# A change to a kernel

A Trainium2 kernel in raw Bass for eight cores. Each change is traced through the code before it is run; then its result is given, and at the end why.

## The inputs

From the reference program:

~~~python
kernel_name = 'mk_prb_d1_jaxref_1024_1ae2ae'
def setup_inputs(seed: int = 0):
    np.random.seed(seed)
    _w = jnp.asarray
    def _L0_attn_setup():
        import jax, jax.numpy as jnp
        import numpy as np
        D_MODEL = 1024
        NUM_HEADS = 16
        D_K = D_MODEL // NUM_HEADS
        key = jax.random.key(seed)
        ks = jax.random.split(key, 9)
        B, S = (2, 2048)
        s = 1.0 / np.sqrt(D_MODEL)
        x = jax.random.normal(ks[0], (B, S, D_MODEL), dtype=jnp.float32)
        wq = jax.random.normal(ks[1], (D_MODEL, D_MODEL), dtype=jnp.float32) * s
        wk = jax.random.normal(ks[2], (D_MODEL, D_MODEL), dtype=jnp.float32) * s
        wv = jax.random.normal(ks[3], (D_MODEL, D_MODEL), dtype=jnp.float32) * s
        wo = jax.random.normal(ks[4], (D_MODEL, D_MODEL), dtype=jnp.float32) * s
        bq = jax.random.normal(ks[5], (D_MODEL,), dtype=jnp.float32) * 0.01
        bk = jax.random.normal(ks[6], (D_MODEL,), dtype=jnp.float32) * 0.01
        bv = jax.random.normal(ks[7], (D_MODEL,), dtype=jnp.float32) * 0.01
        bo = jax.random.normal(ks[8], (D_MODEL,), dtype=jnp.float32) * 0.01
        return {'x': x, 'wq': wq, 'bq': bq, 'wk': wk, 'bk': bk, 'wv': wv, 'bv': bv, 'wo': wo, 'bo': bo}
    _L0_attn_in = _L0_attn_setup()
    def _L0_ffn_setup():
        import jax, jax.numpy as jnp
        import numpy as np
        CAPACITY_FACTOR = 0.5
        key = jax.random.key(seed)
        ks = jax.random.split(key, 5)
        B, S, D, F = (4, 4096, 1024, 4096)
        scale_in = 1.0 / np.sqrt(D)
        scale_ff = 1.0 / np.sqrt(F)
        return {'hidden_states': jax.random.normal(ks[0], (B, S, D), dtype=jnp.float32), 'w_router': jax.random.normal(ks[1], (D,), dtype=jnp.float32) * scale_in, 'W1': jax.random.normal(ks[2], (D, F), dtype=jnp.float32) * scale_in, 'b1': jnp.zeros((F,), dtype=jnp.float32), 'W2': jax.random.normal(ks[3], (F, D), dtype=jnp.float32) * scale_ff, 'b2': jnp.zeros((D,), dtype=jnp.float32)}
    _L0_ffn_in = _L0_ffn_setup()
    _d = {
        "L0_attn_x": _L0_attn_in["x"],
        "L0_attn_wq": _L0_attn_in["wq"],
        "L0_attn_bq": _L0_attn_in["bq"],
        "L0_attn_wk": _L0_attn_in["wk"],
        "L0_attn_bk": _L0_attn_in["bk"],
        "L0_attn_wv": _L0_attn_in["wv"],
        "L0_attn_bv": _L0_attn_in["bv"],
        "L0_attn_wo": _L0_attn_in["wo"],
        "L0_attn_bo": _L0_attn_in["bo"],
        "L0_ffn_w_router": _L0_ffn_in["w_router"],
        "L0_ffn_W1": _L0_ffn_in["W1"],
        "L0_ffn_b1": _L0_ffn_in["b1"],
        "L0_ffn_W2": _L0_ffn_in["W2"],
        "L0_ffn_b2": _L0_ffn_in["b2"],
    }
    _x0 = _d["L0_attn_x"]
    _d["L0_attn_x"] = jax.random.normal(jax.random.fold_in(jax.random.key(seed), 1), (32, 2048, 1024), dtype=_x0.dtype)
    del _x0
    return _d
~~~

## The kernel

This version passes the check below. Parts that the changes do not touch are left out, as marked.

~~~python
import contextlib
import numpy as np
import ml_dtypes
import concourse.bass as bass
from concourse.bass import IndirectOffsetOnAxis as IOA
import concourse.mybir as mybir
from concourse.bass_utils import run_bass_kernel_spmd
F32 = mybir.dt.float32
BF16 = mybir.dt.bfloat16
U32 = mybir.dt.uint32
AF = mybir.ActivationFunctionType
ALU = mybir.AluOpType
# ... lines 13 to 18 left out
    def up(self, event=None, n=1):
        self.count += n
        if event is not None:
            self.values[self.name, event] = self.count
        return self.handle, n
    def at(self, event):
        if self.counting:
            return self.handle, 1
        return self.handle, self.values[self.name, event]
    def name_now(self, event):
        self.values[self.name, event] = self.count
    def now(self):
        return self.handle, self.count
PAIRS = 8
CHUNKS = 4
STEPS = 8
ROWSTEPS = PAIRS * CHUNKS * STEPS
W1SLOTS = 8
TOKSLOTS = 3
WQSLOTS = 4
RING = 4
COST = {"q": 8, "k": 8, "v": 8, "o": 8, "f1": 8, "f2": 8, "ot": 2, "gt": 2, "xt": 2, "fl": 0, "p7": 1, "o7": 1}
def row_projections(r, p):
    return [(w, r, p, n) for w in ("q", "k", "v") for n in range(4)]
def first_projections(r):
    units = [("xt", r, t) for t in range(8)]
    for n in range(4):
        units += [("q", r, 0, n), ("k", r, 0, n), ("v", r, 0, n)]
# ... lines 47 to 52 stand in the diff
    for i, mt in enumerate(tiles):
        if i + 1 < len(tiles):
            units.append(("ot", r, tiles[i + 1]))
        units += [("o", r, mt, 0), ("o", r, mt, 1)]
    return units
def feed_forward(r, ahead):
    head = ahead[-4:]
    units = ahead[:-4]
    for m in range(4):
        units += head[m:m + 1] + [("gt", r, m)]
    for ch in range(2):
        units += [("f1", r, ch, f) for f in range(32)]
        units += [("fl", r, ch, 0), ("fl", r, ch, 1)]
        if ch == 0:
            units += [("gt", r, m) for m in range(4, 7)]
        for s in range(8):
            units += [("f2", r, ch, s, i) for i in range(4)]
            if ch == 0 and s == 0:
                units.append(("gt", r, 7))
    return units
class Plan:
    def __init__(self, R):
# ... lines 75 to 83 stand in the diff
            self.step[u] = self.N
        self.order = self.before + [u for f in self.fill for u in f] + self.after
# ... lines 86 to 96 stand in the diff
            return self.first_ffn(r) if unit[2] < 4 else 0
        if kind == "fl" and unit[3] == 1:
            return self.step[("fl", r, unit[2], 0)] + 1
        if kind == "f2":
            return self.step[("f1", r, unit[2], 31)] + 2
        return 0
    def rows_stored(self, r, mt):
        if r == self.R - 1 and mt >= 8:
            return r * ROWSTEPS + 192 + 8 * (mt // 4 + 1)
        return r * ROWSTEPS + 224 + 8 * (mt // 4 + 1)
    def place_row(self, r):
# ... lines 108 to 119 left out
        for l in range(ROWSTEPS):
# ... lines 121 to 124 left out
            while True:
# ... lines 126 to 140 left out
                if cost > 0 and credit < cost / 2 and not (queue is part and l % 32 >= 28) and l < ROWSTEPS - 1:
                    break
                unit = queue.pop(0)
                self.fill[g].append(unit)
                self.step[unit] = g
                credit -= cost
                left -= cost
        assert not stream and not any(quota)
    def banks(self):
# ... lines 150 to 156 stand in the diff
            else:
                self.turn[u] = len(self.turns)
                self.turns.append(u)
# ... lines 160 to 168 stand in the diff
        pool = [[] for _ in range(N + 1)]
        vec = [[] for _ in range(N + 1)]
        act = [[] for _ in range(N + 1)]
        def put(plan, s, *task):
            plan[min(max(s, 0), N)].append(task)
        for n, u in enumerate(self.token_tiles):
            if n < 16:
                continue
            s = step[self.token_tiles[n - TOKSLOTS]]
            if u[0] == "ot":
                put(sp, max(s, self.rows_stored(u[1], u[2]) + 1), "tok", n)
            elif u[0] == "xt":
                put(sp, max(s, self.ln_step(u[1], u[2]) + 5), "tok", n)
            else:
                put(pool, max(s, self.rank_step(u[1], 15) + 6), "gather", n)
        for r in range(R):
# ... lines 185 to 191 stand in the diff
                for s8 in range(8):
                    i = (2 * r + ch) * 8 + s8
                    s = step[self.f2_unit(i - 2)] if i >= 2 else 78 + i
                    put(sp, s, "w2", i)
            put(sp, step[("f1", r, 1, 31)], "wo", r)
        for n in range(R * PAIRS * 3):
            if n >= WQSLOTS:
                put(sp, step[self.wq_units(n - WQSLOTS)], "wq", n)
            if n % 3 == 2 and n >= 6:
                put(sp, step[self.wq_units(n - 6)], "bv", n // 3)
        for g in range(0, N - 2 * STEPS, STEPS):
            put(sp, g + STEPS, "ostage", g // STEPS)
        for r in range(R):
# ... lines 205 to 209 left out
            if r + 1 < R:
                for t in range(16):
                    a = self.ln_step(r + 1, t)
                    put(sp, a - 4, "x", r + 1, t)
                    put(vec, a, "stats", r + 1, t)
                    put(pool, a, "pow", r + 1, t)
                    put(vec, a + 1, "norm", r + 1, t)
                    put(vec, a + 2, "xn", r + 1, t)
                    put(pool, a + 3, "base", r + 1, t)
                    put(sp, a + 3, "xnst", r + 1, t)
                    put(sp, a + 4, "basest", r + 1, t)
                a = self.ln_step(r + 1, 15)
                put(act, a + 3, "gate", r + 1)
# ... lines 223 to 229 stand in the diff
            k1 = self.rank_step(r, 15)
            put(sp, k1 + 2, "combld", r)
            put(vec, k1 + 5, "index", r)
            for ch in range(2):
                g = step[("f2", r, ch, 7, 3)]
                for i in range(4):
# ... lines 236 to 247 stand in the diff
            put(pool, step[self.wq_units(n - WQSLOTS)] - 10, "cvwq", n)
        for n in range(4):
            put(pool, 140 + 4 * n, "cvwq", n)
# ... lines 251 to 253 left out
        rank = {"pow": 0, "gather": 1, "scatter": 1, "oadd": 2, "oadd7": 3, "comb": 3, "cvw1": 4, "cvwq": 4, "cvw2": 4, "cvwo": 4, "base": 5,
                "tok": 0, "w1": 1, "w2": 1, "wq": 1, "bv": 1, "wo": 1, "bo": 1, "x": 2, "ostage": 3, "scst": 2, "scld": 2, "combld": 2, "xnst": 4, "basest": 4}
        for tasks in sp + pool:
            tasks.sort(key=lambda t: rank[t[0]])
        self.sp, self.pool, self.vec, self.act = sp, pool, vec, act
    def f1_unit(self, i):
        return ("f1", i // 64, i // 32 % 2, i % 32)
    def f2_unit(self, i):
        return ("f2", i // 16, i // 8 % 2, i % 8, 3)
    def wq_units(self, n):
        return (("q", "k", "v")[n % 3], n // 24, n // 3 % 8, 3)
def build_program(S, D, F, R):
    values = {}
    plan = Plan(R)
    _write_program(S, D, F, R, plan, values, True)
    return _write_program(S, D, F, R, plan, values, False)
def _write_program(S, D, F, R, plan, values, counting):
    ST = S // 128
    DT = D // 128
    FT = F // 128
    SEL = S // 2
    NMS = SEL // 128
    N = plan.N
# ... lines 277 to 279 left out
        return nc.dram_tensor(name, shape, dt, kind="ExternalInput").ap()
    def scratch(name, shape, dt):
        return nc.dram_tensor(name, shape, dt, kind="Internal").ap()
# ... lines 283 to 295 left out
    id_h = din("ident", [128, 128], BF16)
    lt_h = din("lower", [128, 128])
    tok_h = din("tokens", [128, ST])
# ... lines 299 to 305 left out
    combd = scratch("combd", [S, 2], F32)
    out_rows = out_hbm.rearrange("r s d -> (r s) d")
    def signal(name):
# ... lines 309 to 315 stand in the diff
    BASE0, XN0 = signals("BASE0", 2), signal("XN0")
    TOK, GATH = signals("TOK", TOKSLOTS), signals("GATH", TOKSLOTS)
    WQ0, WQL, BVL = signals("WQ0", WQSLOTS), signals("WQL", WQSLOTS), signals("BVL", 2)
    W1L, W2L = signals("W1L", W1SLOTS), signals("W2L", 2)
    WOL, BOL = signal("WOL"), signal("BOL")
    OSTG = signals("OSTG", 2)
    OADD, OADD7, SCAT = signals("OADD", 2), signal("OADD7"), signals("SCAT", 4)
    SCST, SCLD, COMBW, COMBR = signal("SCST"), signal("SCLD"), signal("COMBW"), signal("COMBR")
    FILL, SCORE, VALUE, END = signal("FILL"), signal("SCORE"), signal("VALUE"), signal("END")
    ACT, VEC, POOL = signal("ACT"), signal("VEC"), signal("POOL")
    def sb(name, shape, dt=F32):
        return est.enter_context(nc.sbuf_tensor(name, shape, dt))
    bq_sb, bk_sb, b1_sb = sb("bq_sb", [128, DT]), sb("bk_sb", [128, DT]), sb("b1_sb", [128, FT])
    hb1 = sb("hb1", [128, FT])
    b2_sb, wr_sb = sb("b2_sb", [128, D]), sb("wr_sb", [128, D])
# ... lines 331 to 341 stand in the diff
    rka, rkb, rkc = sb("rka", [128, ST]), sb("rkb", [128, ST]), sb("rkc", [128, ST])
    rk_u = sb("rk_u", [128, ST], U32)
    comb_sb = sb("comb_sb", [128, ST, 2])
    comb2 = sb("comb2", [128, 2, NMS, 2])
    idxu = sb("idxu", [128, 2, NMS], U32)
    rec = sb("rec", [128, 2, 4])
    wq_sb = sb("wq_sb", [128, WQSLOTS, DT, 128], BF16)
    xn_T = sb("xn_T", [128, DT, S], BF16)
    q_sb, k_sb = sb("q_sb", [128, 2, S], BF16), sb("k_sb", [128, 2, S], BF16)
    v_sb = sb("v_sb", [128, 2, ST, 2, 66], BF16)
    attn = sb("attn", [128, 2, 2, 2, 512], BF16)
    ostg = sb("ostg", [128, 2, 4, 128], BF16)
    with nc.sbuf_tensor("xn0", [128, ST, D], BF16) as xn0:
# ... lines 355 to 359 left out
    with nc.sbuf_tensor("s16", [2 * ST, 128], F32) as s16:
        pass
    xnb = sb("xnb", [128, 2, D], BF16)
    tok = sb("tok", [128, TOKSLOTS, D], BF16)
    xng_T = sb("xng_T", [128, DT, 512], BF16)
    with nc.sbuf_tensor("x0", [128, ST, D], F32) as x0:
        pass
    with contextlib.ExitStack() as es:
        bo_sb = es.enter_context(nc.sbuf_tensor("bo_sb", [128, D], F32))
        oT = es.enter_context(nc.sbuf_tensor("oT", [128, 2, DT, 128], BF16))
# ... lines 370 to 375 left out
    ps_s = [est.enter_context(nc.psum_tensor(f"ps_s{k}", [128, 1024], F32)) for k in range(2)]
    ps_v = est.enter_context(nc.psum_tensor("ps_v", [128, 2, 512], F32))
    with contextlib.ExitStack() as es:
        ps_t = [es.enter_context(nc.psum_tensor(f"ps_t{k}", [128, DT, 128], BF16)) for k in range(2)]
    ps_f = [est.enter_context(nc.psum_tensor(f"ps_f{k}", [128, 512], F32)) for k in range(2)]
    def step_of(g):
        return g // ROWSTEPS, g // 32 % PAIRS, g // STEPS % CHUNKS, g % STEPS
    def x_tile(r, t):
        return x0[:, t, :] if r == 0 else xst[:, t % 2, :]
    def landed_x(r, t):
        return X0[t].at((r, t)) if r == 0 else XLD[t % 2].at((r, t))
    def stored_base(r, t):
        return BASE0[t // 8].at("all") if r == 0 else BASEST[t % 2].at((r, t))
    def wq_index(r, p, w):
        return (r * PAIRS + p) * 3 + w
    conversions = [("wq", n) for n in range(4, 6)]
    for tasks in plan.pool:
# ... lines 393 to 398 stand in the diff
        if q == 2:
            return [ps_v[:, 0, :], ps_v[:, 1, :]]
        return [ps_f[(len(plan.turns) + n) % 2][:, :] for n in range(2)]
    def end_tile(q):
        return (gy, gs)[q % 2][:, q // 2 * 2:q // 2 * 2 + 2, :].rearrange("p a c -> p (a c)")
    def weights_there(w):
# ... lines 405 to 411 stand in the diff
        def load_wq(n):
            eng.wait_ge(*FILL.at(plan.wq_units(n - WQSLOTS)))
            eng.wait_ge(*converted("wq", n % 24))
# ... lines 415 to 421 stand in the diff
            if kind == "tok":
                n = t[1]
                u = plan.token_tiles[n]
                eng.wait_ge(*FILL.at(plan.token_tiles[n - TOKSLOTS]))
                if u[0] == "ot":
                    eng.wait_ge(*OSTG[u[2] // 4 % 2].at(plan.rows_stored(u[1], u[2]) // STEPS - 1))
                    src = od[u[1] % 2]
                else:
                    eng.wait_ge(*XNST[u[2] % 2].at((u[1], u[2])))
                    src = xnd[u[1] % 2]
                eng.dma_start(out=tok[:, n % TOKSLOTS, :], in_=src[u[2] * 128:(u[2] + 1) * 128, :]).then_inc(*TOK[n % TOKSLOTS].up(n, 16))
            elif kind == "w1":
                i = t[1]
                f = i % 32
                if i >= W1SLOTS:
                    eng.wait_ge(*FILL.at(plan.f1_unit(i - W1SLOTS)))
                if i < W1SLOTS:
                    eng.wait_ge(*XN0.at("all"))
                elif i % 64 < W1SLOTS:
                    eng.wait_ge(*FILL.at(("o", i // 64 - 1, 15, 1)))
                eng.wait_ge(*converted("w1", f // 2))
                eng.dma_start(out=w1_sb[:, i % W1SLOTS].rearrange("p k m -> p (k m)"), in_=w1d[f]).then_inc(*W1L[i % W1SLOTS].up(i, 16))
            elif kind == "w2":
                i = t[1]
                if i >= 2:
                    eng.wait_ge(*FILL.at(plan.f2_unit(i - 2)))
                else:
                    eng.wait_ge(*BASE0[1].at("all"))
# ... lines 450 to 455 left out
            elif kind == "wo":
                r = t[1]
                eng.wait_ge(*FILL.at(("f1", r, 1, 31)))
                eng.wait_ge(*converted("wo", 0))
                eng.dma_start(out=w1_sb[:, :, :, :].rearrange("p k a b -> p (k a b)"), in_=wod).then_inc(*WOL.up(r, 16))
            elif kind == "bo":
                r = t[1]
                eng.wait_ge(*FILL.at(("f2", r, 1, 7, 3)))
                eng.dma_start(out=bo_sb[:, :], in_=bo_h).then_inc(*BOL.up(r, 16))
            elif kind == "x":
# ... lines 466 to 468 left out
                elif r > 1:
                    eng.wait_ge(*BASEST[k % 2].at((r - 1, ST - 2 + k)))
                eng.dma_start(out=xst[:, k % 2, :], in_=x_hbm[r, k * 128:(k + 1) * 128, :]).then_inc(*XLD[k % 2].up((r, k), 16))
            elif kind == "xnst":
                r, k = t[1], t[2]
                eng.wait_ge(*VEC.at(("xn", r, k)))
                if k == 0 and r > 1:
                    eng.wait_ge(*FILL.at(("gt", r - 2, NMS - 1)))
                eng.dma_start(out=xnd[r % 2][k * 128:(k + 1) * 128, :], in_=xnb[:, k % 2, :]).then_inc(*XNST[k % 2].up((r, k), 16))
                XNST[k % 2].name_now(("row", r))
            elif kind == "basest":
                r, k = t[1], t[2]
                eng.wait_ge(*POOL.at(("base", r, k)))
                if r == 0:
                    eng.dma_start(out=out_hbm[r, k * 128:(k + 1) * 128, :], in_=x0[:, k, :]).then_inc(*BASE0[k // 8].up("all", 16))
# ... lines 484 to 486 left out
            elif kind == "ostage":
                b = t[1]
                r, p, c, _ = step_of(b * STEPS)
                eng.wait_ge(*VEC.at(("norm", b)))
                if r > 1 and p == 0 and c < 2:
                    eng.wait_ge(*FILL.at(("ot", r - 2, ST - 1)))
                eng.dma_start(out=od[r % 2, c * 512:(c + 1) * 512, p * 128:(p + 1) * 128].rearrange("(q p) d -> p q d", p=128), in_=ostg[:, b % 2]).then_inc(*OSTG[b % 2].up(b, 16))
            elif kind == "scst":
# ... lines 495 to 498 left out
                eng.dma_start(out=scd[0].rearrange("(t p) -> t p", p=128), in_=s16[r % 2 * ST:(r % 2 + 1) * ST, :]).then_inc(*SCST.up(r, 16))
            elif kind == "scld":
                r = t[1]
                eng.wait_ge(*SCST.at(r))
                if r == 0:
                    eng.wait_ge(*BASE0[0].at("all"))
                else:
                    eng.wait_ge(*FILL.at(("f2", r - 1, 1, 7, 3)))
                eng.dma_start(out=sB[:, :], in_=scd[0].partition_broadcast(128)).then_inc(*SCLD.up(r, 16))
            elif kind == "combld":
                r = t[1]
                eng.wait_ge(*COMBW.at(r))
                if r > 1:
# ... lines 512 to 521 stand in the diff
        for dst, src in ((wr_sb, wr_h), (b2_sb, b2_h), (lt_sb, lt_h)):
            eng.dma_start(out=dst[:, :], in_=src).then_inc(*LATE.up("all", 16))
        eng.dma_start(out=comb_sb[:, :, 0:1], in_=tok_h.unsqueeze(2), allow_slow_non_contiguous=True).then_inc(*LATE.up("all", 16))
        load_bv(1)
        for t in range(ST):
            eng.wait_ge(*ACT.at(("xn0", t)))
            eng.dma_start(out=xnd[0][t * 128:(t + 1) * 128, :], in_=xn0[:, t, :]).then_inc(*XN0.up("all", 16))
        for g in range(N + 1):
            for t in plan.sp[g]:
                task(t)
        for sem in BASEST:
            eng.wait_ge(*sem.at(("row", R - 1)))
        for sem in SCAT:
            eng.wait_ge(*sem.at((R - 1, 1)))
        for mt in (6, 7):
            eng.wait_ge(*OADD[mt % 2].at((R - 1, mt)))
        eng.wait_ge(*OADD7.at("all"))
        for sem in BASE0:
            eng.wait_ge(*sem.at("all"))
    def pool_program(eng):
        done = [0]
        def convert(name, out, in_):
            k = done[0]
            done[0] += 1
# ... lines 546 to 554 stand in the diff
                power(t[1], t[2])
            elif kind == "base":
                r, k = t[1], t[2]
                eng.wait_ge(*VEC.at(("dot", r, k)))
                if r == 0:
                    eng.wait_ge(*ACT.at(("xn0", k)))
                eng.tensor_scalar(x_tile(r, k), x_tile(r, k), r1p[:, k:k + 1], nmr[:, k:k + 1], ALU.mult, ALU.add).then_inc(*POOL.up(("base", r, k)))
            elif kind == "gather":
                n = t[1]
                _, r, m = plan.token_tiles[n]
                eng.wait_ge(*VEC.at(("index", r)))
                eng.wait_ge(*FILL.at(plan.token_tiles[n - TOKSLOTS]))
                if r == 0:
                    eng.wait_ge(*XN0.at("all"))
# ... lines 569 to 574 left out
            elif kind == "scatter":
# ... lines 576 to 580 left out
                eng.indirect_dma_start(
                    out=out_rows, out_offset=IOA(idxu[:, r % 2, m:m + 1], 0), in_=y_sb[:, m % 4, :], in_offset=None,
                    compute_op=ALU.add, element_offset=r * S * D).then_inc(*SCAT[m % 4].up((r, m // 4), 16))
            elif kind == "oadd":
# ... lines 585 to 589 left out
                eng.dma_start(out=out_hbm[r, mt * 128:(mt + 1) * 128, :], in_=ost[:, mt % 2, :], accum_op=ALU.add).then_inc(*OADD[mt % 2].up((r, mt), 16))
            elif kind == "oadd7":
# ... lines 592 to 594 left out
                eng.dma_start(out=out_hbm[r, mt * 128:(mt + 1) * 128, :], in_=y_sb[:, mt % 4, :], accum_op=ALU.add).then_inc(*OADD7.up("all", 16))
# ... lines 596 to 605 left out
                convert(("wq", t[1]), wqkvd[t[1]], wqkv_h[t[1]])
            elif kind == "cvw2":
                convert(("w2", t[1]), w2d[t[1]], w2_h[t[1]])
            elif kind == "cvwo":
# ... lines 610 to 617 stand in the diff
        for g in range(N + 1):
            for t in plan.pool[g]:
                task(t)
        for q in range(4):
            mt = 12 + q
            eng.wait_ge(*(VEC if q % 2 == 0 else ACT).at(("end", q)))
            eng.wait_ge(*OADD[mt % 2].at((R - 1, mt)))
            eng.dma_start(out=out_hbm[R - 1, mt * 128:(mt + 1) * 128, :], in_=end_tile(q), accum_op=ALU.add).then_inc(*OADD7.up("all", 16))
    def tensor_program(eng):
# ... lines 627 to 632 stand in the diff
            kind = u[0]
            if kind == "fl":
# ... lines 635 to 641 stand in the diff
                if p == 0:
                    eng.wait_ge(*(ACT if r == 0 else VEC).at(("xnT", r, 4 * n + 3)))
                if n == 0:
                    eng.wait_ge(*weights_there(w))
                for k in range(DT):
                    mm = eng.matmul(bank[:, :], wq_sb[:, w % WQSLOTS, k, :], xn_T[:, k, n * 512:(n + 1) * 512], start=(k == 0), stop=(k == DT - 1))
            elif kind == "v":
                _, r, p, n = u
# ... lines 650 to 658 left out
            elif kind in ("xt", "ot", "gt"):
                n = plan.token_index[u]
                if n < 16:
                    eng.wait_ge(*ACT.at(("xn0", n)))
                    src = xn0[:, n, :]
                else:
                    eng.wait_ge(*(GATH if kind == "gt" else TOK)[n % TOKSLOTS].at(n))
                    src = tok[:, n % TOKSLOTS, :]
# ... lines 667 to 669 left out
            elif kind == "p7":
                _, r, c = u
                b = (r * PAIRS + PAIRS - 1) * CHUNKS + c
                eng.wait_ge(*VEC.at(("norm", b)))
                tb = ps_t[plan.turn[u] % 2]
                for q in range(8):
                    mm = eng.transpose(tb[:, q, :], ostg[:, b % 2, q % 4, :], id_sb[:, :])
            elif kind == "o7":
                _, r, mt, n = u
                if mt % 4 == 0 and n == 0:
                    eng.wait_ge(*VEC.at(("oT7", r, mt // 4)))
                mm = eng.matmul(bank[:, :], oT[:, mt // 4 % 2, mt % 4, :], wo_sb[:, DT - 1, n * 512:(n + 1) * 512], start=True, stop=True)
            elif kind == "o":
# ... lines 683 to 689 stand in the diff
            elif kind == "f1":
                _, r, ch, f = u
                i = (2 * r + ch) * 32 + f
                if f == 0:
                    eng.wait_ge(*VEC.at(("xngT", r, 4 * ch + 3)))
                eng.wait_ge(*W1L[i % W1SLOTS].at(i))
                for k in range(DT):
                    mm = eng.matmul(bank[:, :], w1_sb[:, i % W1SLOTS, k, :], xng_T[:, k, :], start=(k == 0), stop=(k == DT - 1))
            else:
                _, r, ch, s, i = u
# ... lines 700 to 704 left out
                for f in range(FT):
                    mm = eng.matmul(bank[:, i * 128:(i + 1) * 128], h_sb[:, f, i * 128:(i + 1) * 128], w2_sb[:, n % 2, f, :], start=(f == 0), stop=(f == FT - 1))
            mm.then_inc(*FILL.up(u))
# ... lines 708 to 714 stand in the diff
                    eng.wait_ge(*ACT.at(("exp", g - 1, i)))
                for par in range(2):
                    mm = eng.matmul(ps_s[i][:, par * 512:(par + 1) * 512], k_sb[64 * par:64 * par + 64, p % 2, kt * 128:(kt + 1) * 128],
                                    q_sb[64 * par:64 * par + 64, p % 2, c * 512:(c + 1) * 512], start=True, stop=True)
                mm.then_inc(*SCORE.up((g, i)))
        def value(g):
# ... lines 721 to 727 stand in the diff
                kt = 2 * j + i
                eng.wait_ge(*ACT.at(("exp", g, i)))
                for par in range(2):
                    for q in range(4):
                        mm = eng.matmul(ps_v[:, par, q * 65:(q + 1) * 65], attn[:, g % 2, i, par, q * 128:(q + 1) * 128], v_sb[:, p % 2, kt, par, 0:65],
# ... lines 733 to 739 stand in the diff
        for g in range(N):
            if g + 1 < N:
                score(g + 1)
            for u in plan.fill[g]:
                unit(u)
            value(g)
        for u in plan.after:
            unit(u)
        eng.wait_ge(*VEC.at(("oT7", R - 1, 3)))
# ... lines 749 to 754 left out
    def scalar_program(eng):
        def exps(g):
            for i in range(2):
                eng.activation(attn[:, g % 2, i].rearrange("p a q -> p (a q)"), ps_s[i][:, :], AF.Exp, scale=0.125)._wait_ge(*SCORE.at((g, i))).then_inc(*ACT.up(("exp", g, i)))
        def square(r, ch, f):
# ... lines 760 to 764 left out
            eng.activation(gs[:, i, :], gy[:, i, :], AF.Square)._wait_ge(*VEC.at(("y", r, ch, f))).then_inc(*ACT.up(("square", r, ch, f)))
        def tanh(r, ch, f):
            i = f % RING
            eng.activation(gs[:, i, :], gs[:, i, :], AF.Tanh, scale=8.0 * GA * GB)._wait_ge(*VEC.at(("z", r, ch, f))).then_inc(*ACT.up(("tanh", r, ch, f)))
# ... lines 769 to 773 left out
        def unit(u):
            if u[0] == "f1":
                gelu(u[1], u[2], u[3])
# ... lines 777 to 789 stand in the diff
                exps(g + 1)
            for u in plan.fill[g]:
                unit(u)
            for kind, r in plan.act[g]:
                eng.activation(gth[:, :], sc[:, r % 2, :], AF.Tanh, scale=0.5)._wait_ge(*VEC.at(("score", r))).then_inc(*ACT.up(("gate", r)))
        eng.activation(end_tile(1), ps_s[1][:, :], AF.Identity)._wait_ge(*END.at(1)).then_inc(*ACT.up(("end", 1)))
        eng.wait_ge(*END.at(3))
        for n in range(2):
            eng.activation(end_tile(3)[:, n * 512:(n + 1) * 512], end_bank(3)[n], AF.Identity).then_inc(*ACT.up(("end", 3)))
    def empty0(eng, t):
        turn = plan.turn["xt", 0, t]
        eng.activation(xn_T[:, :, t * 128:(t + 1) * 128], ps_t[turn % 2][:, :, :], AF.Identity)._wait_ge(*FILL.at(("xt", 0, t))).then_inc(*ACT.up(("out of bank", turn)))
        ACT.name_now(("xnT", 0, t))
    def vector_program(eng):
        def v(inst, event=None):
# ... lines 805 to 833 stand in the diff
                eng.wait_ge(*SCST.at(r - 1))
            if t >= 2:
                eng.wait_ge(*XNST[t % 2].at((r, t - 2)))
            elif r > 1:
                eng.wait_ge(*XNST[t % 2].at((r - 1, ST - 2 + t)))
            dot(r, t)
        def normed(r, t):
# ... lines 841 to 846 stand in the diff
                v(eng.transpose(s16[:, 32 * b:32 * b + 32], sc[32 * b:32 * b + 32, :, :].rearrange("p a t -> p (a t)")), ("turned", r))
        def rank(r, t):
            own = sc[:, r % 2, t:t + 1]
            c = slice(t, t + 1)
            if t == 0:
                eng.wait_ge(*ACT.at(("gate", r)))
                if r > 0:
                    eng.wait_ge(*COMBW.at(r - 1))
                v(eng.tensor_scalar(comb_sb[:, :, 1:2], gth[:, :].unsqueeze(2), 0.5, 0.5, ALU.mult, ALU.add))
# ... lines 856 to 861 left out
        def index(r):
            eng.wait_ge(*COMBR.at(r))
            v(eng.tensor_copy(idxu[:, r % 2, :], comb2[:, r % 2, :, 0:1].rearrange("p k c -> p (k c)")), ("index", r))
        def gated(r, m):
            v(eng.tensor_single_scalar(y_sb[:, m % 4, :], y_sb[:, m % 4, :], comb2[:, r % 2, m, 1:2], ALU.mult), ("gated", r, m))
        def hidden(r, ch, f):
            i = f % RING
            eng.wait_ge(*ACT.at(("tanh", r, ch, f)))
            if ch == 0 and f == 0:
                if r == 0:
                    for sem in BASE0:
                        eng.wait_ge(*sem.at("all"))
# ... lines 874 to 881 left out
        def gelu(r, ch, slot, u=None):
            if slot >= 4:
                hidden(r, ch, slot - 4)
            if u is not None:
                turn = plan.turn[u]
                eng.wait_ge(*FILL.at(u))
                if r == 0 and ch == 0 and slot == 0:
                    eng.wait_ge(*XN0.at("all"))
                v(eng.tensor_scalar(gy[:, slot % RING, :], ps_f[turn % 2][:, :], 0.5, hb1[:, slot:slot + 1], ALU.mult, ALU.add), ("y", r, ch, slot))
                VEC.name_now(("out of bank", turn))
            if 2 <= slot <= 33:
                inner(r, ch, slot - 2)
        def tiles_o(r):
            return [u[2] for u in plan.order if u[0] == "ot" and u[1] == r]
        def unit(u):
            kind = u[0]
            if kind == "f1":
                gelu(u[1], u[2], u[3], u)
                return
            if kind == "fl":
# ... lines 902 to 908 stand in the diff
            bank = ps_f[turn % 2]
            eng.wait_ge(*FILL.at(u))
            if kind in ("q", "k"):
                _, r, p, n = u
                dst, bias = (q_sb, bq_sb) if kind == "q" else (k_sb, bk_sb)
                v(eng.tensor_single_scalar(dst[:, p % 2, n * 512:(n + 1) * 512], bank[:, :], bias[:, p:p + 1], ALU.add), out)
            elif kind == "v":
                _, r, p, n = u
                i = r * PAIRS + p
                eng.wait_ge(*BVL[i % 2].at(i))
                v(eng.tensor_add(v_sb[:, p % 2, 4 * n:4 * n + 4, :, 0:64], bank[:, :].rearrange("p (t h c) -> p t h c", t=4, h=2),
                                 bv_sb[:, i % 2, :].rearrange("p (h c) -> p h c", h=2).unsqueeze(1).to_broadcast([128, 4, 2, 64])), out)
            elif kind == "xt":
                _, r, t = u
                v(eng.tensor_copy(xn_T[:, :, t * 128:(t + 1) * 128], ps_t[turn % 2][:, :, :]), out)
                VEC.name_now(("xnT", r, t))
            elif kind == "gt":
# ... lines 926 to 935 stand in the diff
                VEC.name_now(("oT7", r, c))
            elif kind == "o7":
                _, r, mt, n = u
# ... lines 939 to 941 left out
                v(eng.tensor_copy(y_sb[:, mt % 4, n * 512:(n + 1) * 512], bank[:, :]), out)
                VEC.name_now(("last part", r, mt, n))
            elif kind == "o":
                _, r, mt, n = u
# ... lines 946 to 952 left out
            else:
                _, r, ch, s, _ = u
# ... lines 955 to 966 left out
        def task(t):
# ... lines 968 to 978 left out
            elif kind == "turn":
                turn_scores(t[1])
            elif kind == "index":
                index(t[1])
            elif kind == "gated":
                gated(t[1], t[2])
        v(eng.memset(half[:, :], -0.5))
# ... lines 986 to 1009 stand in the diff
            for u in plan.fill[g]:
                unit(u)
            for t in plan.vec[g]:
                task(t)
        divide(N // STEPS - 1)
        for u in plan.after:
            unit(u)
        eng.wait_ge(*END.at(0))
        v(eng.tensor_copy(end_tile(0), ps_s[0][:, :]), ("end", 0))
# ... lines 1019 to 1029 left out
def _host_layouts(inputs, n_cores):
# ... lines 1031 to 1033 left out
    D, F = W1.shape
    DT, FT = D // 128, F // 128
    S = x.shape[1]
# ... lines 1037 to 1056 left out
    B = x.shape[0]
    R = B // n_cores
    return [dict(com, x=np.ascontiguousarray(x[c * R:(c + 1) * R]))
            for c in range(n_cores)]
def kernel(**inputs):
    x = inputs["L0_attn_x"]
    B, S, D = x.shape
# ... lines 1064 to 1069 left out
~~~

## The check

Each version is built for the chip and then run in the instruction-level simulator with its race detector on. The run must end, and the outputs must be finite and agree with the reference within bounds. A version can fail by a data race, a semaphore race, a deadlock, NaN or inf, wrong values, a read of memory that it has not written, or a refusal by the build. The simulator fills memory that was never written with NaN and refuses most reads of bytes that still belong to an earlier tile.

## Change 1, to the kernel above

~~~diff
--- before.py
+++ after.py
@@ -47,6 +47,16 @@
         if n < 2:
             units += [("xt", r, t) for t in range(4 * n + 8, 4 * n + 12)]
     return units
+def very_first_projections():
+    units = [("xt", 0, t) for t in range(5)]
+    for n in range(4):
+        for i, w in enumerate("qkv"):
+            units.append((w, 0, 0, n))
+            if n < 3:
+                units.append(("xt", 0, 4 * n + 5 + i))
+        if n < 2:
+            units.append(("xt", 0, 4 * n + 8))
+    return units
 def out_projection(r, tiles):
     tiles = list(tiles)
     units = [("ot", r, tiles[0])]
@@ -75,9 +85,10 @@
         self.R = R
         self.N = R * ROWSTEPS
         self.fill = [[] for _ in range(self.N + 1)]
-        self.before = [u for u in first_projections(0)]
+        self.before = very_first_projections()
         self.after = [("p7", R - 1, 3)]
         self.step = {u: -1 for u in self.before}
+        self.early = [u for u in self.before if u[0] != "xt"]
         for r in range(R):
             self.place_row(r)
         for u in self.after:
@@ -86,11 +97,11 @@
         self.banks()
         self.loads()
     def first_ffn(self, r):
-        return r * ROWSTEPS + (36 if r == 0 else 44)
+        return r * ROWSTEPS + (51 if r == 0 else 55)
     def ready(self, unit):
         kind, r = unit[0], unit[1]
         if kind in ("ot", "o"):
-            return self.rows_stored(r, unit[2]) + 3
+            return self.rows_stored(r, unit[2]) + (5 if r == self.R - 1 else 3)
         if kind == "p7":
             return r * ROWSTEPS + 224 + 8 * (unit[2] + 1) + 1
         if kind == "gt":
@@ -150,7 +161,7 @@
         self.turn = {}
         self.turns = []
         for u in self.order:
-            if u[0] == "fl":
+            if u[0] == "fl" or u in self.early:
                 continue
             if u[0] == "f2" and u[4] > 0:
                 self.turn[u] = len(self.turns) - 1
@@ -160,9 +171,9 @@
         self.token_tiles = [u for u in self.order if u[0] in ("ot", "gt", "xt")]
         self.token_index = {u: n for n, u in enumerate(self.token_tiles)}
     def ln_step(self, r, t):
-        return (r - 1) * ROWSTEPS + 16 + 12 * t
+        return (r - 1) * ROWSTEPS + 20 + 12 * t
     def rank_step(self, r, t):
-        return r * ROWSTEPS + (12 + t if r == 0 else 4 + 2 * t)
+        return r * ROWSTEPS + (20 + 3 * t // 2 if r == 0 else 3 + 3 * t)
     def loads(self):
         N, R, step = self.N, self.R, self.step
         sp = [[] for _ in range(N + 1)]
@@ -185,7 +196,7 @@
             for ch in range(2):
                 for f in range(32):
                     i = (2 * r + ch) * 32 + f
-                    s = step[self.f1_unit(i - W1SLOTS)] if i >= W1SLOTS else 16 + 2 * i
+                    s = step[self.f1_unit(i - W1SLOTS)] if i >= W1SLOTS else 24 + 2 * i
                     if ch == 0 and f < W1SLOTS and r > 0:
                         s = step[("o", r - 1, 15, 1)]
                     put(sp, s, "w1", i)
@@ -223,7 +234,7 @@
                 put(vec, a + 3, "turn", r + 1)
                 put(sp, a + 4, "scst", r + 1)
             k0 = self.rank_step(r, 0)
-            put(sp, k0 - (2 if r == 0 else 4), "scld", r)
+            put(sp, max(k0 - 4, r * ROWSTEPS) if r else 18, "scld", r)
             for t in range(16):
                 put(vec, self.rank_step(r, t), "rank", r, t)
                 put(pool, self.rank_step(r, t), "comb", r, t)
@@ -236,12 +247,12 @@
                     put(vec, g + 1 + i // 2, "gated", r, 4 * ch + i)
                     put(pool, g + 2 + i // 2, "scatter", r, 4 * ch + i)
         for t in range(16):
-            put(vec, t // 2, "dot0", t)
-            put(pool, t // 2 + 1, "base", 0, t)
-            put(sp, t // 2 + 2, "basest", 0, t)
-        put(act, 9, "gate", 0)
-        put(vec, 8, "turn", 0)
-        put(sp, 9, "scst", 0)
+            put(vec, t, "dot0", t)
+            put(pool, t + 1, "base", 0, t)
+            put(sp, t + 2, "basest", 0, t)
+        put(act, 17, "gate", 0)
+        put(vec, 16, "turn", 0)
+        put(sp, 17, "scst", 0)
         for k in range(16):
             put(pool, 1 + 3 * k, "cvw1", k)
         for n in range(6, 24):
@@ -309,7 +320,7 @@
         return Signal(est.enter_context(nc.semaphore(name)), name, values, counting)
     def signals(name, n):
         return [signal(f"{name}{k}") for k in range(n)]
-    CONST, LATE = signal("CONST"), signal("LATE")
+    IDL, CONST, LATE = signal("IDL"), signal("CONST"), signal("LATE")
     CONV = signals("CONV", 2)
     X0 = signals("X0", 16)
     XLD, BASEST, XNST = signals("XLD", 2), signals("BASEST", 2), signals("XNST", 2)
@@ -331,11 +342,11 @@
     id_sb = sb("id_sb", [128, 128], BF16)
     lt_sb = sb("lt_sb", [128, 128])
     bv_sb = sb("bv_sb", [128, 2, 128])
-    half = sb("half", [128, 1])
+    half = sb("half", [128, 2])
     bn6 = sb("bn6", [128, 2, 6])
     mv = sb("mv", [128, ST, 2])
     ve, r0, rt = sb("ve", [128, ST]), sb("r0", [128, ST]), sb("rt", [128, ST])
-    nm, nmr, r1p = sb("nm", [128, ST]), sb("nmr", [128, ST]), sb("r1p", [128, ST])
+    nmr, r1p = sb("nmr", [128, ST]), sb("r1p", [128, ST])
     r_sb, dots = sb("r_sb", [128, ST]), sb("dots", [128, ST])
     sc = sb("sc", [128, 2, ST])
     gth = sb("gth", [128, ST])
@@ -393,6 +404,13 @@
         conversions += [(t[0][2:], t[1]) for t in tasks if t[0] in ("cvw1", "cvwq", "cvw2", "cvwo")]
     def converted(kind, n):
         return CONV[conversions.index((kind, n)) % 2].at((kind, n))
+    def early_bank(u):
+        j = plan.early.index(u)
+        return ps_s[j // 2 % 2][:, j % 2 * 512:j % 2 * 512 + 512]
+    def left_early(u):
+        return (VEC if u[0] == "v" else ACT).at(("early", u))
+    def projected(u):
+        return left_early(u) if u in plan.early else VEC.at(("out of bank", plan.turn[u]))
     def end_bank(q):
         if q < 2:
             return [ps_s[q][:, 0:512], ps_s[q][:, 512:1024]]
@@ -405,7 +423,7 @@
         return WQ0[w].at(w) if w < WQSLOTS else WQL[w % WQSLOTS].at(w)
     def emptied(turn):
         u = plan.turns[turn]
-        if u[0] == "xt" and u[1] == 0:
+        if u[0] == "ot" or u[0] == "xt" and u[1] == 0:
             return ACT.at(("out of bank", turn))
         return VEC.at(("out of bank", turn))
     def sync_program(eng):
@@ -415,7 +433,7 @@
             eng.dma_start(out=wq_sb[:, n % WQSLOTS].rearrange("p k m -> p (k m)"), in_=wqkvd[n % 24]).then_inc(*WQL[n % WQSLOTS].up(n, 16))
         def load_bv(i):
             if i >= 2:
-                eng.wait_ge(*VEC.at(("out of bank", plan.turn[plan.wq_units(3 * i - 4)])))
+                eng.wait_ge(*projected(plan.wq_units(3 * i - 4)))
             eng.dma_start(out=bv_sb[:, i % 2, :], in_=bv_h[i % PAIRS]).then_inc(*BVL[i % 2].up(i, 16))
         def task(t):
             kind = t[0]
@@ -512,10 +530,10 @@
                     for sem in SCAT:
                         eng.wait_ge(*sem.at((r - 2, 1)))
                 eng.dma_start(out=comb2[:, r % 2], in_=combd[0:SEL].rearrange("(k p) c -> p k c", p=128)).then_inc(*COMBR.up(r, 16))
-        eng.dma_start(out=id_sb[:, :], in_=id_h).then_inc(*CONST.up("all", 16))
+        eng.dma_start(out=id_sb[:, :], in_=id_h).then_inc(*IDL.up("ident", 16))
         for t in range(ST):
             eng.dma_start(out=x0[:, t, :], in_=x_hbm[0, t * 128:(t + 1) * 128, :]).then_inc(*X0[t].up((0, t), 16))
-            if t == 4:
+            if t == 9:
                 for dst, src in ((bq_sb, bq_h), (bk_sb, bk_h), (b1_sb, b1_h)):
                     eng.dma_start(out=dst[:, :], in_=src).then_inc(*CONST.up("all", 16))
                 load_bv(0)
@@ -546,9 +564,9 @@
             if k >= 2:
                 eng.wait_ge(*CONV[k % 2].now())
             eng.dma_start(out=out, in_=in_).then_inc(*CONV[k % 2].up(name, 16))
-        def power(r, t):
+        def power(r, t, n=1):
             eng.wait_ge(*VEC.at(("var", r, t)))
-            eng.tensor_tensor(r0[:, t:t + 1], ve[:, t:t + 1], half[:, 0:1], ALU.pow).then_inc(*POOL.up(("pow", r, t)))
+            eng.tensor_tensor(r0[:, t:t + n], ve[:, t:t + n], half[:, 0:n], ALU.pow).then_inc(*POOL.up(("pow", r, t)))
         def task(t):
             kind = t[0]
             if kind == "pow":
@@ -610,8 +628,8 @@
                 convert(("wo", 0), wod, wo_h)
         for n in range(WQSLOTS):
             eng.dma_start(out=wq_sb[:, n].rearrange("p k m -> p (k m)"), in_=wqkv_h[n]).then_inc(*WQ0[n].up(n, 16))
-        for t in range(ST):
-            power(0, t)
+        for t in range(0, ST, 2):
+            power(0, t, 2)
             if t in (8, 10):
                 n = 4 + (t - 8) // 2
                 convert(("wq", n), wqkvd[n], wqkv_h[n])
@@ -627,6 +645,10 @@
         def heads_of(u):
             return DT - 1 if u[1] == R - 1 and u[2] >= 8 else DT
         def bank_free(u):
+            if u in plan.early:
+                if plan.early.index(u) >= 4:
+                    eng.wait_ge(*left_early(plan.early[plan.early.index(u) - 4]))
+                return
             if plan.turn[u] >= 2:
                 eng.wait_ge(*emptied(plan.turn[u] - 2))
         def unit(u):
@@ -635,7 +657,7 @@
                 return
             if kind != "f2" or u[4] == 0:
                 bank_free(u)
-            bank = ps_f[plan.turn[u] % 2]
+            bank = early_bank(u) if u in plan.early else ps_f[plan.turn[u] % 2]
             if kind in ("q", "k"):
                 _, r, p, n = u
                 w = wq_index(r, p, 0 if kind == "q" else 1)
@@ -683,7 +705,7 @@
                 _, r, mt, n = u
                 if n == 0:
                     eng.wait_ge(*WOL.at(r))
-                    eng.wait_ge(*VEC.at(("oT", r, mt)))
+                    eng.wait_ge(*ACT.at(("oT", r, mt)))
                 heads = heads_of(u)
                 for k in range(heads):
                     mm = eng.matmul(bank[:, :], oT[:, mt % 2, k, :], wo_sb[:, k, n * 512:(n + 1) * 512], start=(k == 0), stop=(k == heads - 1))
@@ -708,7 +730,10 @@
         def score(g):
             r, p, c, j = step_of(g)
             if c == 0 and j == 0:
-                eng.wait_ge(*VEC.at(("out of bank", plan.turn["k", r, p, 3])))
+                eng.wait_ge(*projected(("k", r, p, 3)))
+                if g == 0:
+                    for u in plan.early[-4:]:
+                        eng.wait_ge(*left_early(u))
             for i in range(2):
                 kt = 2 * j + i
                 if g > 0:
@@ -721,7 +746,7 @@
             r, p, c, j = step_of(g)
             if j == 0:
                 if c == 0:
-                    eng.wait_ge(*VEC.at(("out of bank", plan.turn["v", r, p, 3])))
+                    eng.wait_ge(*projected(("v", r, p, 3)))
                 if g > 0:
                     eng.wait_ge(*VEC.at(("norm", g // STEPS - 1)))
             for i in range(2):
@@ -733,7 +758,7 @@
                                         start=(kt == 0 and q == 0), stop=(kt == ST - 1), skip_group_check=True)
             mm.then_inc(*VALUE.up(g))
         eng.wait_ge(*VEC.at("ones"))
-        eng.wait_ge(*CONST.at("all"))
+        eng.wait_ge(*IDL.at("ident"))
         for u in plan.before:
             unit(u)
         score(0)
@@ -777,13 +802,29 @@
             elif u[0] == "fl":
                 gelu(u[1], u[2], 32 + 2 * u[3])
                 gelu(u[1], u[2], 33 + 2 * u[3])
-        eng.wait_ge(*CONST.at("all"))
+            elif u[0] == "ot":
+                _, r, mt = u
+                turn = plan.turn[u]
+                eng.activation(oT[:, mt % 2], ps_t[turn % 2][:, :, :], AF.Identity)._wait_ge(*FILL.at(u)).then_inc(*ACT.up(("out of bank", turn)))
+                ACT.name_now(("oT", r, mt))
+        def early(u):
+            kind, _, _, n = u
+            dst, bias = (q_sb, bq_sb) if kind == "q" else (k_sb, bk_sb)
+            if u == plan.early[0]:
+                eng.wait_ge(*CONST.at("all"))
+            eng.activation(dst[:, 0, n * 512:(n + 1) * 512], early_bank(u), AF.Identity, bias=bias[:, 0:1])._wait_ge(*FILL.at(u)).then_inc(*ACT.up(("early", u)))
         for t in range(ST):
             eng.wait_ge(*X0[t].at((0, t)))
             eng.activation(xn0[:, t, :], x0[:, t, :], AF.Identity, bias=nmr[:, t:t + 1], scale=r_sb[:, t:t + 1])._wait_ge(*VEC.at(("r1p", 0, t))).then_inc(*ACT.up(("xn0", t)))
             if t > 0:
                 empty0(eng, t - 1)
+            if t > 4 and t % 4 == 1:
+                early(("q", 0, 0, t // 4 - 1))
+            if t > 4 and t % 4 == 2:
+                early(("k", 0, 0, t // 4 - 1))
         empty0(eng, ST - 1)
+        early(("q", 0, 0, 3))
+        early(("k", 0, 0, 3))
         exps(0)
         for g in range(N):
             if g + 1 < N:
@@ -805,29 +846,37 @@
             if VEC.count:
                 inst._wait_ge(*VEC.now())
             inst.then_inc(*VEC.up(event))
-        def stats(r, t):
+        def moments(r, t):
             eng.wait_ge(*landed_x(r, t))
             for k in range(2):
                 v(eng.bn_stats(bn6[:, k, :], x_tile(r, t)[:, k * 512:(k + 1) * 512]))
             v(eng.bn_aggr(mv[:, t, :], bn6[:, :, :]))
+        def stats(r, t):
+            moments(r, t)
             if r > 0 and t == 0:
                 eng.wait_ge(*POOL.at(("base", r - 1, ST - 1)))
             v(eng.tensor_scalar(ve[:, t:t + 1], mv[:, t, 1:2], 1.0, 1e-5, ALU.mult, ALU.add), ("var", r, t))
         def scale(r, t):
             c = slice(t, t + 1)
             eng.wait_ge(*POOL.at(("pow", r, t)))
-            for src, dst in ((r0, rt), (rt, r_sb)):
-                v(eng.tensor_mul(dst[:, c], src[:, c], src[:, c]))
-                v(eng.tensor_mul(dst[:, c], dst[:, c], ve[:, c]))
-                v(eng.tensor_scalar(dst[:, c], dst[:, c], -0.5, 1.5, ALU.mult, ALU.add))
-                v(eng.tensor_mul(dst[:, c], dst[:, c], src[:, c]))
-            v(eng.tensor_scalar(nm[:, c], mv[:, t, 0:1], -1.0, None, ALU.mult))
-            v(eng.tensor_mul(nmr[:, c], nm[:, c], r_sb[:, c]))
+            v(eng.scalar_tensor_tensor(rt[:, c], r0[:, c], ve[:, c], r0[:, c], ALU.mult, ALU.mult))
+            v(eng.tensor_scalar(rt[:, c], rt[:, c], -0.5, 1.5, ALU.mult, ALU.add))
+            v(eng.tensor_mul(r_sb[:, c], rt[:, c], r0[:, c]))
+            v(eng.scalar_tensor_tensor(nmr[:, c], mv[:, t, 0:1], -1.0, r_sb[:, c], ALU.mult, ALU.mult))
             v(eng.tensor_scalar(r1p[:, c], r_sb[:, c], 1.0, None, ALU.add), ("r1p", r, t))
+        def scale_two(t):
+            c = slice(t, t + 2)
+            eng.wait_ge(*POOL.at(("pow", 0, t)))
+            v(eng.tensor_mul(rt[:, c], r0[:, c], r0[:, c]))
+            v(eng.tensor_mul(rt[:, c], rt[:, c], ve[:, c]))
+            v(eng.tensor_scalar(rt[:, c], rt[:, c], -0.5, 1.5, ALU.mult, ALU.add))
+            v(eng.tensor_mul(r_sb[:, c], rt[:, c], r0[:, c]))
+            v(eng.scalar_tensor_tensor(nmr[:, c], mv[:, c, 0:1].rearrange("p t c -> p (t c)"), -1.0, r_sb[:, c], ALU.mult, ALU.mult))
+            v(eng.tensor_scalar(r1p[:, c], r_sb[:, c], 1.0, None, ALU.add), ("r1p", 0, t))
+            VEC.name_now(("r1p", 0, t + 1))
         def dot(r, t):
             c = slice(t, t + 1)
-            v(eng.scalar_tensor_tensor(xnb[:, t % 2, :], x_tile(r, t), nm[:, c], wr_sb[:, :], ALU.add, ALU.mult, accum_out=dots[:, c]), ("dot", r, t))
-            v(eng.tensor_mul(sc[:, r % 2, c], dots[:, c], r_sb[:, c]), ("score", r))
+            v(eng.scalar_tensor_tensor(xnb[:, t % 2, :], x_tile(r, t), mv[:, t, 0:1], wr_sb[:, :], ALU.subtract, ALU.mult, accum_out=dots[:, c]), ("dot", r, t))
         def norm_rows(r, t):
             scale(r, t)
             if t == 0 and r > 1:
@@ -841,6 +890,7 @@
             v(eng.tensor_scalar(xnb[:, t % 2, :], x_tile(r, t), r_sb[:, t:t + 1], nmr[:, t:t + 1], ALU.mult, ALU.add), ("xn", r, t))
             VEC.name_now(("dot", r, t))
         def turn_scores(r):
+            v(eng.tensor_mul(sc[:, r % 2, :], dots[:, :], r_sb[:, :]), ("score", r))
             if r > 0:
                 eng.wait_ge(*XNST[0].at((r, ST - 2)))
             for b in range(4):
@@ -902,7 +952,7 @@
                 gelu(u[1], u[2], 32 + 2 * u[3])
                 gelu(u[1], u[2], 33 + 2 * u[3])
                 return
-            if kind == "f2" and u[4] < 3 or kind == "xt" and u[1] == 0:
+            if kind == "f2" and u[4] < 3 or kind == "xt" and u[1] == 0 or kind == "ot":
                 return
             turn = plan.turn[u]
             out = ("out of bank", turn)
@@ -926,10 +976,6 @@
                 _, r, m = u
                 v(eng.tensor_copy(xng_T[:, :, m % 4 * 128:(m % 4 + 1) * 128], ps_t[turn % 2][:, :, :]), out)
                 VEC.name_now(("xngT", r, m))
-            elif kind == "ot":
-                _, r, mt = u
-                v(eng.tensor_copy(oT[:, mt % 2], ps_t[turn % 2][:, :, :]), out)
-                VEC.name_now(("oT", r, mt))
             elif kind == "p7":
                 _, r, c = u
                 v(eng.tensor_copy(oT[:, c % 2, 0:4], ps_t[turn % 2][:, 0:4, :]), out)
@@ -986,24 +1032,27 @@
         v(eng.memset(sc[:, :, :], 0.0))
         v(eng.memset(rka[:, :], 0.0))
         v(eng.memset(v_sb[:, :, :, :, 64:65], 1.0), "ones")
-        units = list(plan.before)
-        def projections0():
-            while units and units[0][0] != "xt":
-                unit(units.pop(0))
-        for t in range(ST):
-            stats(0, t)
+        def early(u):
+            _, _, _, n = u
+            if n == 0:
+                eng.wait_ge(*BVL[0].at(0))
+            eng.wait_ge(*FILL.at(u))
+            v(eng.tensor_add(v_sb[:, 0, 4 * n:4 * n + 4, :, 0:64], early_bank(u).rearrange("p (t h c) -> p t h c", t=4, h=2),
+                             bv_sb[:, 0, :].rearrange("p (h c) -> p h c", h=2).unsqueeze(1).to_broadcast([128, 4, 2, 64])), ("early", u))
+        for t in range(0, ST, 2):
+            moments(0, t)
+            moments(0, t + 1)
+            v(eng.tensor_scalar(ve[:, t:t + 2], mv[:, t:t + 2, 1:2].rearrange("p t c -> p (t c)"), 1.0, 1e-5, ALU.mult, ALU.add), ("var", 0, t))
             if t > 0:
-                scale(0, t - 1)
-            if t == 1:
-                eng.wait_ge(*CONST.at("all"))
-                v(eng.tensor_scalar(hb1[:, :], b1_sb[:, :], 0.5, None, ALU.mult))
-            while units and units[0][0] == "xt" and units[0][2] < t - 1:
-                units.pop(0)
-                projections0()
-        scale(0, ST - 1)
+                scale_two(t - 2)
+            if t > 8 and t % 4 == 2:
+                early(("v", 0, 0, t // 4 - 2))
+        scale_two(ST - 2)
+        eng.wait_ge(*CONST.at("all"))
+        v(eng.tensor_scalar(hb1[:, :], b1_sb[:, :], 0.5, None, ALU.mult))
+        early(("v", 0, 0, 2))
+        early(("v", 0, 0, 3))
         eng.wait_ge(*LATE.at("all"))
-        for u in units:
-            unit(u)
         for g in range(N):
             if g % STEPS == 0 and g > 0:
                 divide(g // STEPS - 1)
~~~

### Trace

1. The diff in order.
- `very_first_projections`: new order of row 0's `xt`, `q`, `k`, `v` units; `plan.early` holds the 12 that are not `xt`, and `banks()` gives them no turn.
- Steps moved: `first_ffn`, `ready` for `ot`/`o` on the last row, `ln_step`, `rank_step`, `w1`, `scld`, `dot0`, `base`, `basest`, `gate`, `turn`, `scst`.
- `IDL` split from `CONST`; `half` is [128,2]; `nm` goes.
- `early_bank`, `left_early`, `projected`: four half tiles of `ps_s`.
- `emptied`: `ot` leaves its bank on ACT.
- `power` two columns wide for row 0.
- Tensor: `bank_free`, bank choice, waits for `oT`, `score`, `value`, `IDL`.
- Scalar: `ot` copy, `early` for q and k.
- Vector: `moments`, shorter `scale`, `scale_two`, `dot` from `mv`, score product moved to `turn_scores`, `early` for v.

2. Unit order. The function yields xt0..4, q0, xt5, k0, xt6, v0, xt7, xt8; q1, xt9, k1, xt10, v1, xt11, xt12; q2, xt13, k2, xt14, v2, xt15; q3, k3, v3. The `xt` run 0 to 15 in order, so `token_index` equals t for `n < 16`, and turns 0..15 belong to them. Turn 16 waits `emptied(14)`, an ACT event that `empty0` writes. Removing 12 turns leaves parity consistent, since `end_bank` uses `len(plan.turns)`.

3. Early banks. `ps_s[j // 2 % 2]` with half `j % 2`: j=0..3 use four separate 2 KiB banks, j=4 returns to the first. `bank_free` for j≥4 waits `left_early` of j-4. Could `score(0)` overwrite an unread projection? Units 8..11 (v2, q3, k3, v3) are the last holders, and `for u in plan.early[-4:]` waits for all four. Closed.

4. Can the three engines block one another in the prologue?
- ACT t=5: `empty0` 4, then q0. Tensor reaches q0 after xt4 and needs xnT 3, written at t=4.
- ACT t=6: `empty0` 5 (xt5 follows q0), then k0.
- t=10: k1 is j=4 and waits q0, already out.
- t=13: q2 is j=6 and waits v0 from Vector. Vector emits v0 at t=10 (10//4-2=0), after `scale_two(8)`, so r1p through 9 exists; v0 needs only xt6 before it on Tensor.
- Vector t=14: v1 needs xt10 and k1; r1p through 13 exists by then.
- k2 waits q1, v2 waits k1, q3 waits v1, k3 waits q2, v3 waits k2; each emptier precedes in its engine's program. `empty0(15)` needs xt15, behind v2, which needs k1.

No cycle appears. `CONST` is issued by SP after x tile 9 without waiting, so ACT's wait at q0 is met.

5. Who waits for the constants? ACT waits `CONST` (three DMAs, full count) at q0, before `bq_sb` and `bk_sb`. Vector waits it before `hb1` and before later q/k units. Tensor needs only `id_sb`, under `IDL.at("ident")`. Early v waits `BVL[0].at(0)` at n=0. Covered.

6. Readers of row 0's q, k, v. `score(0)` waits ACT's k3 event; ACT is strict FIFO by the Trainium skill and q3 precedes k3. `value` waits Vector's v3. `load_bv(2)` asks `wq_units(2)` = ("v",0,0,3), which `projected` maps to the early event, so no missing turn is looked up.

7. Statistics by pairs. `("var",0,t)` is named for even t; `power(0,t,2)` and `scale_two(t)` use the same even names, and `("r1p",0,t+1)` is named separately for ACT. The conversions at t = 8 and 10 survive step 2. The stride-2 merge of `mv[:, c, 0:1]` has the form of the existing `comb2` merge, whose size-1 last dimension is folded; only that size-1 dimension vanishes, so the view is a step-2 run of two. One Newton step instead of two: -0.5·r0²·ve+1.5 times r0 still refines a `pow` seed. `(mean * -1) * r_sb` equals the old `nmr`; `x - mean` equals `x + nm`.

8. Does `mv` now live too short for `dot`? Row 0's dots run at steps 0..15; `moments(1,0)` runs at ln_step(1,0)=20 on the same engine. For later rows dot follows its own stats, and each `v` waits on the preceding Vector count. `moments` now precedes the `POOL base` wait, yet Pool reads `nmr`, `r1p` and `ve`, not `mv`; those are written after the wait. Harmless.

9. Score product. `turn_scores(0)` at 16 follows dot 15 at step 15; `gate` at 17 waits `("score", 0)`. For row r, turn and gate both sit at a+3; ACT waits Vector, and Vector's turn does not wait on that gate.

10. `s16` shares bytes with `xnb` (freed before `xnb` is made). `t == 0 and r > 1` guards the `SCST` wait, so row 1 lacks it. Could `dot(1,0)` overwrite `s16` while `scst` 0 reads it? norm(1,0) is at 21; rank(0,0) is at 20 on the same engine and consumes `sB`, loaded by `scld` after `SCST.at(0)`. The `SCLD` wait itself is in left-out lines; with it, the margin is one step, but it holds.

11. Later steps. rank(0,15)=42, combld 44, index 47, gather 48, ffn 51. Row r: 48, 50, 53, 54, 55. Each of these steps comes before Tensor's first `gt`. `scld` for r≥1 remains at r*256. `base` for row 0 at t+1 follows dot at t; `basest` t+2 reaches 17, while `scld` at 18 needs BASE0[0], issued by 9. Row r+1's last LN tile is at 200; where `xt` is placed is in left-out lines.

12. `oT` on ACT. `oT` takes bytes freed by `x0`. Vector held the BASE0 wait in `hidden`; is ACT ordered after it? ACT's later tanh waits Vector z events, after that wait, and `ot` comes later; Tensor's f2 also needs hidden's output. Slot reuse: each `ot` is issued after the `o` units of the tile two places before it in the unit order, so its FILL covers those reads. p7's Vector write to `oT` against ACT's write: o waits ACT, then p7's FILL follows, provided p7 is behind o, which intact data already required. Tensor's `o` and `emptied` both name ACT. ACT, Vector and Tensor walk `fill[g]` in one order, and the waits for `ot` and `oT` name the same or an earlier unit, so these waits add no cycle among the three.

13. Forecast: no fault follows from the printed lines. The riskiest new access is row 1's write into `xnb` over `s16`, held by rank(0,0) at 20 before norm at 21; next the `ps_s` reuse, closed by `for u in plan.early[-4:]`. Remaining doubt lies in the left-out placement code.

Verdict before the run: it passes the check (chance of passing: 80 in 100).

### Result

The version passed the check. It also gave the right result on a Trainium2 chip.

## Why change 1 passed

A near version deadlocked:

~~~text
DeadlockException: Deadlock detected!
simulate(): machine quiescent with 17 timeline(s) still parked — deadlock:
  core 0 I-161: parked on SemWait { wait: SyncWait { sync_type: semaphore, id: 176, ant_name: Some("VEC"), wait_mode: sem_ge_imm, wait_value: Some(154), wait_reg: None }, receive_overhead_ns: 0 }
  core 0 I-2493: parked on SemWait { wait: SyncWait { sync_type: semaphore, id: 176, ant_name: Some("VEC"), wait_mode: sem_ge_imm, wait_value: Some(149), wait_reg: None }, receive_overhead_ns: 8 }
[cut]
~~~

From that version to this one:

~~~diff
--- before.py
+++ after.py
@@ -172,5 +172,5 @@
         self.token_index = {u: n for n, u in enumerate(self.token_tiles)}
     def ln_step(self, r, t):
-        return (r - 1) * ROWSTEPS + 16 + 12 * t
+        return (r - 1) * ROWSTEPS + 20 + 12 * t
     def rank_step(self, r, t):
         return r * ROWSTEPS + (20 + 3 * t // 2 if r == 0 else 3 + 3 * t)
~~~

Row 1's first layer-norm tile could break it. On Vector, `stats(1, 0)` holds `eng.wait_ge(*POOL.at(("base", r - 1, ST - 1)))`, so it needs `base(0, 15)` before it writes `var(1, 0)`. On Pool, `power(1, 0)` waits for `var(1, 0)`. Pool runs its tasks in program order, and `plan.pool` is sorted inside each step with `"pow": 0` before `"base": 5`.

The change moves `base` from `t // 2 + 1` to `t + 1`, so `base(0, 15)` goes from step 8 to step 16. With `ln_step(1, 0)` at 16, `pow(1, 0)` lands in that same step and sorts first: Pool waits for Vector, and Vector waits for a base queued behind that wait. With 20 in place of 16, `pow` is at step 20, after `base(0, 15)`. That start is the line that holds, and the rule comes from the code.

The near version's message fits. At step 16 `stats` is put before `turn`, so if `var(1, 0)` is VEC 149, the score product is 150 and the four transposes end at 154. The instruction waiting for 149 is then likely `power(1, 0)`, and the one waiting for 154 likely `scst` of row 0. The message names neither instruction's engine.

The trace in hindsight. The forecast was right, but no step tested the order that decides it. Step 8 reached the `POOL base` wait and asked only about `mv`, closing with "Harmless"; the order of `pow(1, 0)` and `base(0, 15)` on Pool was not examined. Step 13's riskiest place, `xnb` over `s16`, is not what the near version failed on.

Step 8 is false in "`moments` now precedes the `POOL base` wait": the old `stats` already ran its `bn_stats` and `bn_aggr` before that wait. Steps 10, 11 and 12 rest partly on left-out lines or on inferred buffer placement. The pass, and the right result on a chip, answer the doubts about the `ps_s` reuse and the single refinement for the inputs run.

To carry over. When a change shifts the step of one task kind in a schedule whose steps are sorted by rank, check each pair of tasks on one engine joined through a wait on another, here `pow` of row 1 and the last `base` of row 0, for landing in the same step in the wrong order.
